# A change to a kernel

A Trainium2 kernel in raw Bass. Each change is traced through the code before it is run; then its result is given, and at the end why.

## The inputs

From the reference program:

~~~python
kernel_name = 'mk_adj_preln_d4_adj_r2_e1b605'
~~~

The reference program's inputs, by name, type and shape:

~~~text
x: float32 [128, 128, 128]
adj: float32 [128, 128]
L0_gnn_Wg0: float32 [128, 128]
L0_gnn_bg0: float32 [128]
L0_gnn_Wg1: float32 [128, 128]
L0_gnn_bg1: float32 [128]
L0_gnn_Wih: float32 [4, 512, 128]
L0_gnn_Whh: float32 [4, 512, 128]
L0_gnn_bih: float32 [4, 512]
L0_gnn_bhh: float32 [4, 512]
L1_gnn_Wqkv: float32 [128, 384]
L1_gnn_Wo: float32 [128, 128]
L2_gnn_W: float32 [3, 128, 128]
L2_gnn_bias: float32 [128]
L3_gnn_W_lin: float32 [128, 128]
L3_gnn_W_val: float32 [128, 128]
L3_gnn_a: float32 [4, 32]
L3_gnn_W_out: float32 [128, 128]
L3_gnn_src: int32 [256]
L3_gnn_dst: int32 [256]
~~~

## The kernel

This version passes the check below. Parts that the changes do not touch are left out, as marked.

~~~python
from contextlib import ExitStack
import concourse.bass as bass
from concourse import mybir
F32 = mybir.dt.float32
F32R = mybir.dt.float32r
I32 = mybir.dt.int32
ALU = mybir.AluOpType
ACT = mybir.ActivationFunctionType
AXX = mybir.AxisListType.X
P = 128
EPS = 1e-5
LOG_EPS = 1e-8
# ... lines 13 to 15 left out
I, F, G, O = range(4)
def sync_names(nc, ctx, names):
    return {n: ctx.enter_context(nc.semaphore(n)) for n in names.split()}
def four_layers(nc, x_in, adj, adjT, Wg0, bg0, Wg1, bg1, WihT, WhhT, bihT, bhhT, WqkvT, Wo, W2, bias2,
                WlvT, a_col, WoutT, src_row, src_col, dst_row, dst_col, out):
    B = x_in.shape[0]
    T = C = P
# ... lines 23 to 25 left out
    E = src_row.shape[1]
    EC = E // P
    NB = 16
    TURNS = B // NB
    with ExitStack() as ctx:
        def sb(name, shape, dt=F32):
            return ctx.enter_context(nc.sbuf_tensor(name, shape, dt))
        passed = ctx.enter_context(nc.semaphore("passed"))
        def wait_apart(eng, sem, value):
            eng.wait_ge(sem, value)
            eng.sem_inc(passed, 1)
        def scope():
            stack = ctx.enter_context(ExitStack())
            return stack, lambda name, shape, dt=F32: stack.enter_context(nc.sbuf_tensor(name, shape, dt))
        x = sb("x", [P, B, C])
        ps = ctx.enter_context(nc.psum_tensor("ps", [P, 8, 512], F32))
        ident = sb("ident", [P, P])
        ones = sb("ones", [P, P])
        w_g = sb("w_g", [P, 2, P])
        cut0 = sb("cut0", [P, P])
        add1 = sb("add1", [P, P])
        b_lstm = sb("b_lstm", [P, SKIPS * 4])
        adjT_sb = sb("adjT_sb", [P, P])
        m_qk = sb("m_qk", [P, P])
# ... lines 50 to 57 stand in the diff
        w_out = sb("w_out", [P, P])
        a_blk = sb("a_blk", [P, HEADS])
        iota_p = sb("iota_p", [P, EC])
        hot_s = sb("hot_s", [P, E])
        hot_d = sb("hot_d", [P, E], F32R)
        hot_sd = sb("hot_sd", [P, E], F32R)
# ... lines 64 to 69 left out
        half = sb("half", [P, NB])
        stats = sb("stats", [P, NB, 6])
        mv = sb("mv", [P, NB, 2])
        rstd = sb("rstd", [P, NB])
        shift = sb("shift", [P, NB])
        hn = sb("hn", [P, NB, C])
        def norm_stats(b0, k, n, done, slot=0):
            for j in range(k, k + n):
                nc.vector.bn_stats(stats[:, slot + j],
                                   x[:, bass.ds(b0 + j, 1), :].rearrange("p a c -> p (a c)")).then_inc(done, 1)
        def norm_aggr(k, n, done):
            for j in range(k, k + n):
                nc.vector.bn_aggr(mv[:, j], stats[:, j]).then_inc(done, 1)
        def norm_apply(b0, k, n, done, slot=0):
            for j in range(k, k + n):
                nc.vector.tensor_scalar(hn[:, slot + j], x[:, bass.ds(b0 + j, 1), :].rearrange("p a c -> p (a c)"),
                                        mv[:, slot + j, 0:1], rstd[:, slot + j:slot + j + 1], ALU.subtract,
                                        ALU.mult).then_inc(done, 1)
        GB = NB // 2
# ... lines 89 to 96 left out
        def make_rstd(pool, i, g):
            wait_apart(pool, sa(g, "a_aggr"), i * GB + GB)
            r = rstd[:, g * GB:(g + 1) * GB]
            nc.gpsimd.tensor_scalar(r, mv[:, g * GB:(g + 1) * GB, 1], EPS, None, ALU.add).then_inc(sa(g, "a_var"), 1)
            pool.wait_ge(sa(g, "a_var"), i + 1)
            nc.gpsimd.tensor_tensor(r, r, half[:, 0:GB], ALU.pow).then_inc(sa(g, "a_rstd"), 1)
            sh = shift[:, g * GB:(g + 1) * GB]
            nc.gpsimd.tensor_scalar(sh, mv[:, g * GB:(g + 1) * GB, 0], -1.0, None, ALU.mult).then_inc(
# ... lines 105 to 107 left out
            nc.gpsimd.tensor_tensor(sh, sh, r, ALU.mult).then_inc(sa(g, "a_shift"), 1)
        def relu_norm(act, i, g, k, n):
            if k == 0:
                act.wait_ge(sa(g, "a_shift"), i + 1)
            for j in range(g * GB + k, g * GB + k + n):
                nc.scalar.activation(hn[:, j], x[:, bass.ds(turn_start(i) + j, 1), :].rearrange("p a c -> p (a c)"),
                                     ACT.Relu, bias=shift[:, j:j + 1], scale=rstd[:, j:j + 1]).then_inc(
                                         sa(g, "a_hn"), 1)
        part0, tmp0 = scope()
        w_hi = tmp0("w_hi", [P, 2, SKIPS, 4, P], F32R)
        w_lo = tmp0("w_lo", [P, 2, SKIPS, 4, P], F32R)
# ... lines 119 to 124 stand in the diff
        b_ih = tmp("b_ih", [P, SKIPS * 4])
        b_hh = tmp("b_hh", [P, SKIPS * 4])
        adj_sb = tmp("adj_sb", [P, P])
        wqkvT = tmp("wqkvT", [P, 3, P])
        wo_sb = tmp("wo_sb", [P, P])
        adj_diag = tmp("adj_diag", [P, P])
# ... lines 131 to 145 left out
        S = sync_names(nc, ctx, "ld_e ld_x0 ld_lstm ld_w ld_x1 ld_x pool_made dve_made w_high w_low pool_link dve_link "
                                "act_link pe_srt pe_w pe_b0 pe_adj")
        with nc.Block() as block:
            @block.sync
            def _(sp):
                ends = ((ends_row[:, 0], src_row.to_broadcast([P, E])), (ends_row[:, 1], dst_row.to_broadcast([P, E])),
                        (ends_col[:, 0], src_col), (ends_col[:, 1], dst_col))
                for dst, s in ends:
                    sp.dma_start(dst, s).then_inc(S["ld_e"], 16)
                sp.dma_start(x[:, 0:NB, :], x_in[0:NB].rearrange("b t c -> t b c")).then_inc(S["ld_x0"], 16)
                for dst, s in ((w_raw[:, 0], WihT), (w_raw[:, 1], WhhT), (b_ih[:], bihT), (b_hh[:], bhhT)):
                    sp.dma_start(dst, s).then_inc(S["ld_lstm"], 16)
                for dst, s in ((adj_sb[:], adj), (adjT_sb[:], adjT), (w_g[:, 0], Wg0), (w_g[:, 1], Wg1),
# ... lines 159 to 163 left out
                    sp.dma_start(dst, s).then_inc(S["ld_w"], 16)
                for i in range(1, TURNS):
                    sp.dma_start(x[:, i * NB:(i + 1) * NB, :],
                                 x_in[i * NB:(i + 1) * NB].rearrange("b t c -> t b c")).then_inc(
# ... lines 168 to 172 left out
            def _(pool):
                n = [0]
                def link(ins):
                    n[0] += 1
                    ins.then_inc(S["pool_link"], 1)
                    pool.wait_ge(S["pool_link"], n[0])
# ... lines 179 to 182 left out
                nc.gpsimd.memset(ones[:], 1.0).then_inc(S["pool_made"], 1)
# ... lines 184 to 193 left out
                pool.wait_ge(S["w_high"], 2)
                nc.gpsimd.tensor_tensor(lo_all[1], w_all[1], hi_all[1].bitcast(F32), ALU.subtract).then_inc(
# ... lines 196 to 207 left out
            def _(dve):
                n = [0]
                def link(ins):
                    n[0] += 1
                    ins.then_inc(S["dve_link"], 1)
                    dve.wait_ge(S["dve_link"], n[0])
# ... lines 214 to 247 left out
                link(nc.vector.tensor_tensor(is_less[:, 1:E], srt[:, 0, 1:E], srt[:, 0, 0:E - 1], ALU.not_equal))
                link(nc.vector.tensor_scalar(cut_f[:, 1:E], is_less[:, 1:E], CUT, None, ALU.mult))
                link(nc.vector.tensor_copy(cut_b[:, 0:E - 1], cut_f[:, 1:E]))
                dve.wait_ge(S["ld_lstm"], n_lstm)
                link(nc.vector.tensor_tensor(b_lstm[:], b_ih[:], b_hh[:], ALU.add))
                dve.wait_ge(S["w_high"], 1)
# ... lines 254 to 264 stand in the diff
                link(nc.vector.tensor_tensor(picked[:], ps[:, 4, 0:EC * P].rearrange("p (c m) -> p c m", c=EC),
                                             hot_dT[:], ALU.mult))
                link(nc.vector.tensor_reduce(rank[:], picked[:], AXX, ALU.add))
                nc.vector.tensor_scalar(rank[:], rank[:], LOG_EPS, None, ALU.add).then_inc(S["dve_made"], 1)
                dve.wait_ge(S["pe_b0"], 1)
                link(nc.vector.tensor_tensor(add1[:], ps[:, 6, 0:P], b1_bc[:], ALU.add))
            @block.scalar
            def _(act):
                for g in range(2):
                    relu_norm(act, 0, g, 0, GB)
                act.wait_ge(S["ld_lstm"], n_lstm)
                for k in range(2):
# ... lines 277 to 282 stand in the diff
            @block.tensor
            def _(pe):
                pe.wait_ge(S["dve_made"], 1)
                for k in range(2):
                    for c in range(EC):
                        nc.tensor.matmul(ps[:, 0, k * E:(k + 1) * E], rep[:, k, c], perm[:, c],
                                         start=(c == 0), stop=(c == EC - 1))
                for r in range(EC):
                    for c in range(EC):
                        ins = nc.tensor.matmul(ps[:, 1, 2 * r:2 * r + 2], perm[:, c, r * P:(r + 1) * P],
                                               ends_colf[:, c], start=(c == 0), stop=(c == EC - 1))
# ... lines 294 to 300 stand in the diff
                    S["pe_w"], 1)
                pe.wait_ge(S["dve_made"], 2)
                for c in range(EC):
                    ins = nc.tensor.matmul(ps[:, 4, c * P:(c + 1) * P], hot_s[:, c * P:(c + 1) * P], adj_sb[:],
                                           start=True, stop=True)
# ... lines 306 to 338 left out
        def interleave(engine, parts):
            def turn(i, first, last):
                for n in range(ITEMS):
                    for do, g, behind in parts:
                        if n >= behind:
                            do(i, g, n - behind, not last, not first)
                        elif not first:
                            do(i - 1, g, n - behind + ITEMS, True, True)
# ... lines 347 to 372 left out
        def hidden(k, g):
            p, j, last, w0, w = steps[k]
# ... lines 375 to 378 left out
        with nc.Block() as block:
            @block.gpsimd
            def _(pool):
# ... lines 382 to 392 left out
            def _(dve):
# ... lines 394 to 401 left out
                def item(i, g, n, more, before):
# ... lines 403 to 429 left out
                    elif n >= STEP:
                        k = n - STEP
                        p, j, last, w0, w = steps[k]
# ... lines 433 to 459 left out
            def _(act):
# ... lines 461 to 473 left out
                def gates(i, g, n, *_):
                    k = n - STEP
                    if k >= 0:
                        p, j, last, w0, w = steps[k]
                        for m, z in enumerate(gates_of[k]):
# ... lines 479 to 481 left out
                            nc.scalar.activation(gate[:, g, z, 0:w * GB], gate_bank(g, k, m)[:, 0:w * GB],
                                                 ACT.Tanh if z == G else ACT.Sigmoid,
                                                 bias=b_lstm[:, 4 * (p - 1) + z:4 * (p - 1) + z + 1]).then_inc(
# ... lines 485 to 497 left out
            def _(pe):
                def term(g, k, m, z, src, v_hi, v_lo, start, stop, half):
                    p, _, _, _, w = steps[k]
                    dst = gate_bank(g, k, m)[:, 0:w * GB]
# ... lines 502 to 505 left out
                def input_share(i, g, n, *_):
                    k = n - STEP
                    if k >= 0 and steps[k][1] > 0:
                        p, j, _, w0, w = steps[k]
# ... lines 510 to 514 left out
                def step(i, g, k):
                    p, j, last, w0, w = steps[k]
# ... lines 517 to 586 left out
        part, tmp = scope()
        W1 = 4
        QB = NB // W1
# ... lines 590 to 592 left out
        prob = tmp("prob", [P, W1, QB, T])
        probT = tmp("probT", [P, W1, QB, T])
        nmax = tmp("nmax", [P, NB])
        rsum = tmp("rsum", [P, NB])
        rinv = tmp("rinv", [P, NB])
        S = sync_names(nc, ctx, "b_stats b_aggr b_var b_rstd b_hn b_hTp b_hT b_qp b_q b_vp b_v b_sp b_s b_max b_e b_pTp "
# ... lines 599 to 608 stand in the diff
                        elif not first:
                            stage(i - 1, what, g + W1, True, True)
            turn(0, True, False)
# ... lines 612 to 619 stand in the diff
        def bank(what, g):
            return ps[:, BANK[what][g % 2]]
        def by4(ap, n=QB):
            return ap.rearrange("p (b t) -> p b t", b=n)
        def group_rstd(pool, s, count, g):
            r = rstd[:, g * QB:(g + 1) * QB]
            wait_apart(pool, s["aggr"], count * QB + QB)
            nc.gpsimd.tensor_scalar(r, mv[:, g * QB:(g + 1) * QB, 1], EPS, None, ALU.add).then_inc(s["var"], 1)
            pool.wait_ge(s["var"], count + 1)
            nc.gpsimd.tensor_tensor(r, r, half[:, 0:QB], ALU.pow).then_inc(s["rstd"], 1)
        NORM = {n: S["b_" + n] for n in ("stats", "aggr", "var", "rstd")}
        with nc.Block() as block:
            @block.gpsimd
            def _(pool):
# ... lines 634 to 640 stand in the diff
                    count = i * W1 + g + 1
                    if what == SCORE:
                        dve.wait_ge(S["b_sp"], count)
                        nc.vector.tensor_tensor(prob[:, g], by4(bank(SCORE, g)),
                                                adj_causal[:].unsqueeze(1).to_broadcast([P, QB, T]),
                                                ALU.add).then_inc(S["b_s"], 1)
                        dve.wait_ge(S["b_s"], count)
                        nc.vector.tensor_reduce(nmax[:, g * QB:(g + 1) * QB], prob[:, g], AXX, ALU.max,
                                                negate=True).then_inc(S["b_max"], 1)
                    elif what == STATS:
                        norm_stats(turn_start(i + 1), g * QB, QB, S["b_stats"])
                        wait_apart(dve, S["b_stats"], i * NB + (g + 1) * QB)
                        norm_aggr(g * QB, QB, S["b_aggr"])
                    elif what == OUT1:
                        dve.wait_ge(S["b_e"], count)
                        nc.vector.reciprocal(rinv[:, g * QB:(g + 1) * QB], rsum[:, g * QB:(g + 1) * QB]).then_inc(
                            S["b_inv"], 1)
                        dve.wait_ge(S["b_op"], count)
                        dve.wait_ge(S["b_inv"], count)
                        for b in range(QB):
                            xs = x[:, bass.ds(i * NB + g * QB + b, 1), :].rearrange("p a c -> p (a c)")
                            ins = nc.vector.scalar_tensor_tensor(xs, bank(OUT1, g)[:, b * C:(b + 1) * C],
                                                                 rinv[:, g * QB + b:g * QB + b + 1], xs,
                                                                 ALU.mult, ALU.add)
                        ins.then_inc(S["b_o"], 1)
                    elif what == APPLY:
# ... lines 667 to 673 stand in the diff
                    act.wait_ge(sem, count)
                    nc.scalar.activation(dst, by4(src), func).then_inc(done, 1)
                def stage(i, what, g, more, before):
                    count = i * W1 + g + 1
                    if what == HT:
                        copy(S["b_hTp"], count, hT1[:, g], bank(HT, g), S["b_hT"], ACT.Relu)
                    elif what == QK:
                        copy(S["b_qp"], count, hmT[:, g], bank(QK, g), S["b_q"])
                    elif what == VAL:
                        copy(S["b_vp"], count, val[:, g], bank(VAL, g), S["b_v"])
                    elif what == EXP:
                        act.wait_ge(S["b_max"], count)
                        for b in range(QB):
                            n = g * QB + b
                            ins = nc.scalar.activation(prob[:, g, b], prob[:, g, b], ACT.Exp, bias=nmax[:, n:n + 1],
                                                       accum_out=rsum[:, n:n + 1])
# ... lines 690 to 696 stand in the diff
                    for b in range(QB):
                        ins = product(dst[:, b * T:(b + 1) * T], b)
                    ins.then_inc(done, 1)
                def stage(i, what, g, more, before):
                    count = i * W1 + g + 1
                    if what == HT:
                        if before:
                            pe.wait_ge(S["b_hn"], (count - W1) * QB)
                        four(bank(HT, g), lambda dst, b: nc.tensor.transpose(dst, hn[:, g * QB + b], ident[:]),
                             S["b_hTp"])
                    elif what == QK:
                        pe.wait_ge(S["b_hT"], count)
                        nc.tensor.matmul(bank(QK, g), m_qk[:], hT1[:, g].rearrange("p b t -> p (b t)"),
                                         start=True, stop=True).then_inc(S["b_qp"], 1)
                    elif what == VAL:
                        if before or g > 0:
                            pe.wait_ge(S["b_v"], count - 1)
                        four(bank(VAL, g), lambda dst, b: nc.tensor.matmul(dst, hT1[:, g, b], w_vo[:],
                                                                           start=True, stop=True), S["b_vp"])
                    elif what == SCORE:
                        pe.wait_ge(S["b_q"], count)
                        if before or g > 1:
                            pe.wait_ge(S["b_s"], count - 2)
                        four(bank(SCORE, g), lambda dst, b: nc.tensor.matmul(dst, hmT[:, g, b], hT1[:, g, b],
                                                                             start=True, stop=True), S["b_sp"])
                    elif what == PT:
                        pe.wait_ge(S["b_e"], count)
                        four(bank(PT, g), lambda dst, b: nc.tensor.transpose(dst, prob[:, g, b], ident[:]),
                             S["b_pTp"])
                    elif what == OUT1:
                        pe.wait_ge(S["b_pT"], count)
                        pe.wait_ge(S["b_v"], count)
                        if before or g > 1:
# ... lines 730 to 840 stand in the diff
        HB = QB // 2
        NV = 1
# ... lines 843 to 855 stand in the diff
            return ps[:, 1:3].rearrange("p a (b k c) -> p a b k c", b=2, k=2)[:, :, :, k]
        def by22(buf):
            return buf[:].rearrange("p (a b) c -> p a b c", a=2)
        with nc.Block() as block:
            def steps_of(engine, step):
# ... lines 861 to 867 left out
            def _(pool):
                def scale_and_shift(n, before):
# ... lines 870 to 873 left out
                    nc.gpsimd.tensor_scalar(rstd[:, 0:QB], mv[:, 0:QB, 1], EPS, None, ALU.add).then_inc(S["d_var"], 1)
                    nc.gpsimd.tensor_scalar(shift[:, 0:QB], mv[:, 0:QB, 0], -1.0, None, ALU.mult).then_inc(
                        S["d_nmean"], 1)
                    pool.wait_ge(S["d_var"], n + 1)
                    nc.gpsimd.tensor_tensor(rstd[:, 0:QB], rstd[:, 0:QB], half[:, 0:QB], ALU.pow).then_inc(
# ... lines 879 to 881 left out
                    nc.gpsimd.tensor_tensor(shift[:, 0:QB], shift[:, 0:QB], rstd[:, 0:QB], ALU.mult).then_inc(
# ... lines 883 to 887 left out
            def _(dve):
# ... lines 889 to 896 left out
                def normalise(n, before=True):
# ... lines 898 to 900 left out
                    for j in range(NV):
                        nc.vector.tensor_scalar(hn[:, j], x[:, bass.ds(n * QB + j, 1), :].rearrange("p a c -> p (a c)"),
                                                rstd[:, j:j + 1], shift[:, j:j + 1], ALU.mult, ALU.add).then_inc(
                                                    S["d_hnv"], 1)
                def low_hT(n):
                    dve.wait_ge(S["d_hTh"], n + 1)
                    nc.vector.scalar_tensor_tensor(hT_lo[:], by4(ps[:, 0]), 0.0, hT_hi[:].bitcast(F32),
                                                   ALU.max, ALU.subtract).then_inc(S["d_hTl"], 1)
                def step(n, before, more):
                    dve.wait_ge(S["d_xqh"], n + 1)
                    nc.vector.tensor_tensor(by22(xq_lo), part_of_x(0), by22(xq_hi).bitcast(F32),
                                            ALU.subtract).then_inc(S["d_xql"], 1)
# ... lines 913 to 920 left out
                    for k in range(2):
                        dve.wait_ge(S["d_rl"], n * 2 + k + 1)
                        nc.vector.scalar_tensor_tensor(
                            lr[:, 2 * k:2 * k + 2].rearrange("p b e -> p (b e)"), ps[:, 3 + k], SLOPE, rl[:, k],
                            ALU.mult, ALU.add).then_inc(S["d_lr"], 1)
                def add_log(n):
                    dve.wait_ge(S["d_lgp"], n + 1)
                    nc.vector.tensor_tensor(lg[:, :, bass.ds(n * GH, GH)],
                                            ps[:, 5, 0:EC * GH].rearrange("p (c m) -> p c m", c=EC),
                                            log_a[:].unsqueeze(2).to_broadcast([P, EC, GH]), ALU.add).then_inc(
# ... lines 931 to 940 left out
            def _(act):
                def relu_norm(n, before=True):
# ... lines 943 to 945 left out
                    for j in range(NV, QB):
                        nc.scalar.activation(hn[:, j], x[:, bass.ds(n * QB + j, 1), :].rearrange("p a c -> p (a c)"),
                                             ACT.Relu, bias=shift[:, j:j + 1], scale=rstd[:, j:j + 1]).then_inc(
                                                 S["d_hns"], 1)
                def high_hT(n):
                    act.wait_ge(S["d_hTp"], n + 1)
                    nc.scalar.activation(hT_hi[:], by4(ps[:, 0]), ACT.Relu).then_inc(S["d_hTh"], 1)
                def step(n, before, more):
                    act.wait_ge(S["d_xp"], n + 1)
                    nc.scalar.activation(by22(xq_hi), part_of_x(0), ACT.Copy).then_inc(S["d_xqh"], 1)
# ... lines 956 to 960 left out
                    nc.scalar.activation(xv[:, bass.ds(n * QB, QB), :].rearrange("p (k b) c -> p k b c", k=2),
                                         part_of_x(1), ACT.Copy).then_inc(S["d_xv"], 1)
                    for k in range(2):
# ... lines 964 to 966 left out
                        nc.scalar.activation(rl[:, k], ps[:, 3 + k], ACT.Relu, scale=1.0 - SLOPE).then_inc(
# ... lines 968 to 973 left out
            def _(pe):
                def transpose(n):
                    pe.wait_ge(S["d_hnv"], (n + 1) * NV)
                    pe.wait_ge(S["d_hns"], (n + 1) * (QB - NV))
                    for b in range(QB):
                        ins = nc.tensor.transpose(ps[:, 0, b * T:(b + 1) * T], hn[:, b], ident[:])
                    ins.then_inc(S["d_hTp"], 1)
# ... lines 981 to 990 left out
                def step(n, before, more):
# ... lines 992 to 995 left out
                    for b in range(QB):
                        dst = ps[:, 1 + b // 2, (b % 2) * 2 * C:(b % 2 + 1) * 2 * C]
# ... lines 998 to 1007 left out
                    for k in range(2):
                        for b in range(2):
                            dst = ps[:, 3 + k, b * E:(b + 1) * E]
                            nc.tensor.matmul(dst, xq_hi[:, 2 * k + b], hot_sd[:], start=True, stop=False)
                            ins = nc.tensor.matmul(dst, xq_lo[:, 2 * k + b], hot_sd[:], start=False, stop=True)
                        ins.then_inc(S["d_zp"], 1)
# ... lines 1014 to 1019 stand in the diff
        ex = tmp("ex", [P, EC, B * HEADS])
        att = tmp("att", [P, EC, B * HEADS])
        xv_hi = tmp("xv_hi", [P, QB * C], F32R)
        xv_lo = tmp("xv_lo", [P, QB * C], F32R)
        va = tmp("va", [P, EC, QB, C])
        y3 = tmp("y3", [P, QB, T])
        S = sync_names(nc, ctx, "e_lgTp e_fb e_m e_sub e_exp e_exTp e_ex e_denp e_inv e_att e_xvh e_xvl e_vp e_va "
                                "e_yp e_y e_op e_o e_st")
        with nc.Block() as block:
            @block.sync
            def _(sp):
                with sp.Fori(0, NG) as n:
                    sp.wait_ge(S["e_o"], n + 1)
                    sp.dma_start(out[bass.ds(n * QB, QB)].rearrange("b t c -> t b c"),
                                 x[:, bass.ds(n * QB, QB), :]).then_inc(S["e_st"], 16)
                sp.wait_ge(S["e_st"], 16 * NG)
            @block.gpsimd
            def _(pool):
                def low_values(n):
                    pool.wait_ge(S["e_xvh"], n + 1)
                    nc.gpsimd.tensor_tensor(xv_lo[:], xv[:, bass.ds(n * QB, QB), :].rearrange("p b c -> p (b c)"),
                                            xv_hi[:].bitcast(F32), ALU.subtract).then_inc(S["e_xvl"], 1)
# ... lines 1042 to 1044 left out
            def _(dve):
                for s in range(BH):
                    src = ps[:, s, 0:E]
                    dve.wait_ge(S["e_lgTp"], s + 1)
                    nc.vector.tensor_tensor_scan(fwd[:, s], cut_f[:], src, 0.0, ALU.add, ALU.max).then_inc(
# ... lines 1050 to 1055 left out
                    nc.vector.tensor_tensor(bwd[:, s], src, fwd[:, s], ALU.subtract).then_inc(S["e_sub"], 1)
# ... lines 1057 to 1060 left out
                def attention(n):
# ... lines 1062 to 1064 left out
                    nc.vector.tensor_tensor(att[:, :, cols], att[:, :, cols], ex[:, :, cols], ALU.mult).then_inc(
                        S["e_att"], 1)
                def weigh(n):
                    dve.wait_ge(S["e_att"], n + 1)
                    for k in range(2):
                        for c in range(EC):
                            if k == 0:
                                dve.wait_ge(S["e_vp"], n * EC + c + 1)
                            nc.vector.tensor_tensor(
# ... lines 1074 to 1077 left out
                                ALU.mult).then_inc(S["e_va"], 1)
                def finish(n):
                    xs = x[:, bass.ds(n * QB, QB), :]
                    dve.wait_ge(S["e_op"], n + 1)
                    nc.vector.tensor_tensor(xs, xs, by4(ps[:, 7]), ALU.add).then_inc(S["e_o"], 1)
# ... lines 1083 to 1090 left out
            def _(act):
                def high_values(n, before):
# ... lines 1093 to 1095 left out
                    nc.scalar.activation(xv_hi[:], xv[:, bass.ds(n * QB, QB), :].rearrange("p b c -> p (b c)"),
                                         ACT.Copy).then_inc(S["e_xvh"], 1)
                def copy_y(n):
                    act.wait_ge(S["e_yp"], n + 1)
                    nc.scalar.activation(y3[:], by4(ps[:, 6]), ACT.Copy).then_inc(S["e_y"], 1)
# ... lines 1101 to 1111 left out
            def _(pe):
# ... lines 1113 to 1194 left out
~~~

## The check

Each version is built for the chip and then run in the instruction-level simulator with its race detector on. The run must end, and the outputs must be finite and agree with the reference within bounds. A version can fail by a data race, a semaphore race, a deadlock, NaN or inf, wrong values, a read of memory that it has not written, or a refusal by the build. The simulator fills memory that was never written with NaN and refuses most reads of bytes that still belong to an earlier tile.

## Change 1, to the kernel above

~~~diff
--- before.py
+++ after.py
@@ -50,8 +50,9 @@
         w_vo = sb("w_vo", [P, P])
         adj_causal = sb("adj_causal", [P, P])
         adj_ul = sb("adj_ul", [P, 2, P])
-        diag_bc = sb("diag_bc", [P, P])
-        w2_sb = sb("w2_sb", [P, 3, P])
+        diag_col = sb("diag_col", [P, 1])
+        w2_hi = sb("w2_hi", [P, 3 * P], F32R)
+        w2_lo = sb("w2_lo", [P, 3 * P], F32R)
         bias2_bc = sb("bias2_bc", [P, P])
         lv_hi = sb("lv_hi", [P, 2 * P], F32R)
         lv_lo = sb("lv_lo", [P, 2 * P], F32R)
@@ -119,6 +120,7 @@
         part, tmp = scope()
         w_raw = tmp("w_raw", [P, 2, SKIPS * 4 * P])
         w_lv = tmp("w_lv", [P, 2 * P])
+        w2_sb = tmp("w2_sb", [P, 3, P])
         b0_col = tmp("b0_col", [P, 1])
         b1_bc = tmp("b1_bc", [P, P])
         b0_part = tmp("b0_part", [P, P])
@@ -254,11 +256,14 @@
                 link(nc.vector.tensor_tensor(lo_all[0], w_all[0], hi_all[0].bitcast(F32), ALU.subtract))
                 dve.wait_ge(S["w_high"], 3)
                 link(nc.vector.tensor_tensor(lv_lo[:], w_lv[:], lv_hi[:].bitcast(F32), ALU.subtract))
+                dve.wait_ge(S["w_high"], 4)
+                link(nc.vector.tensor_tensor(w2_lo[:], w2_sb[:].rearrange("p k o -> p (k o)"), w2_hi[:].bitcast(F32),
+                                             ALU.subtract))
                 dve.wait_ge(S["pe_w"], 1)
                 link(nc.vector.tensor_scalar(b0_part[:], ps[:, 5, 0:P], b0_col[:, 0:1], None, ALU.mult))
                 nc.vector.memset(is_less[:, 0:1], 0.0).then_inc(S["dve_made"], 1)
                 link(nc.vector.tensor_scalar(cut0[:], b0_part[:], -1.0, None, ALU.mult))
-                link(nc.vector.tensor_copy(diag_bc[:], ps[:, 2, 0:P]))
+                link(nc.vector.tensor_reduce(diag_col[:], adj_diag[:], AXX, ALU.add))
                 link(nc.vector.tensor_scalar(m_qk[:], ps[:, 3, 0:P], float(C) ** -0.5, None, ALU.mult))
                 link(nc.vector.tensor_copy(w_vo[:], ps[:, 3, P:2 * P]))
                 dve.wait_ge(S["pe_adj"], 1)
@@ -277,6 +282,7 @@
                     nc.scalar.activation(hi_all[k], w_all[k], ACT.Copy).then_inc(S["w_high"], 1)
                 act.wait_ge(S["ld_w"], n_w)
                 nc.scalar.activation(lv_hi[:], w_lv[:], ACT.Copy).then_inc(S["w_high"], 1)
+                nc.scalar.activation(w2_hi[:], w2_sb[:].rearrange("p k o -> p (k o)"), ACT.Copy).then_inc(S["w_high"], 1)
                 act.wait_ge(S["dve_made"], 4)
                 act.wait_ge(S["pool_made"], 2)
                 nc.scalar.activation(log_a[:], rank[:], ACT.Ln).then_inc(S["act_link"], 1)
@@ -294,7 +300,6 @@
                 ins.then_inc(S["pe_srt"], 1)
                 pe.wait_ge(S["ld_w"], n_w)
                 pe.wait_ge(S["pool_made"], 2)
-                nc.tensor.matmul(ps[:, 2, 0:P], ones[:], adj_diag[:], start=True, stop=True)
                 nc.tensor.matmul(ps[:, 5, 0:P], ones[:], adjT_sb[:], start=True, stop=True)
                 nc.tensor.matmul(ps[:, 3, 0:P], wqkvT[:, 0], wqkvT[:, 1], start=True, stop=True)
                 nc.tensor.matmul(ps[:, 3, P:2 * P], wqkvT[:, 2], wo_sb[:], start=True, stop=True).then_inc(
@@ -599,10 +604,10 @@
                                 "b_pT b_op b_inv b_o")
         HT, PT, QK, VAL, SCORE, OUT1, EXP, STATS, APPLY = range(9)
         BESIDE = [(HT, 0), (PT, 2), (QK, 0), (VAL, 0), (EXP, 1), (SCORE, 0), (STATS, 0), (OUT1, 2), (APPLY, 1)]
-        def pipeline(engine, stage):
+        def pipeline(engine, stage, beside):
             def turn(i, first, last):
                 for step in range(W1):
-                    for what, behind in BESIDE:
+                    for what, behind in beside:
                         g = step - behind
                         if g >= 0:
                             stage(i, what, g, not last, not first)
@@ -612,8 +617,8 @@
             with engine.Fori(1, TURNS - 1) as i:
                 turn(i, False, False)
             turn(TURNS - 1, False, True)
-            for step in range(max(behind for _, behind in BESIDE)):
-                for what, behind in BESIDE:
+            for step in range(max(behind for _, behind in beside)):
+                for what, behind in beside:
                     if behind > step:
                         stage(TURNS - 1, what, step - behind + W1, False, True)
         BANK = {HT: (0, 0), QK: (1, 1), VAL: (2, 2), PT: (3, 3), SCORE: (4, 5), OUT1: (6, 7)}
@@ -634,7 +639,7 @@
                 def stage(i, what, g, more, before):
                     if what == STATS:
                         group_rstd(pool, NORM, i * W1 + g, g)
-                pipeline(pool, stage)
+                pipeline(pool, stage, BESIDE)
             @block.vector
             def _(dve):
                 def stage(i, what, g, more, before):
@@ -667,7 +672,7 @@
                         dve.wait_ge(S["b_hTp"], count)
                         dve.wait_ge(S["b_rstd"], count)
                         norm_apply(turn_start(i + 1), g * QB, QB, S["b_hn"])
-                pipeline(dve, stage)
+                pipeline(dve, stage, BESIDE)
             @block.scalar
             def _(act):
                 def copy(sem, count, dst, src, done, func=ACT.Copy):
@@ -690,7 +695,7 @@
                         ins.then_inc(S["b_e"], 1)
                     elif what == PT:
                         copy(S["b_pTp"], count, probT[:, g], bank(PT, g), S["b_pT"])
-                pipeline(act, stage)
+                pipeline(act, stage, BESIDE)
             @block.tensor
             def _(pe):
                 def four(dst, product, done):
@@ -730,111 +735,127 @@
                             pe.wait_ge(S["b_o"], count - 2)
                         four(bank(OUT1, g), lambda dst, b: nc.tensor.matmul(dst, probT[:, g, b], val[:, g, b],
                                                                             start=True, stop=True), S["b_op"])
-                pipeline(pe, stage)
+                pipeline(pe, stage, BESIDE)
         part.close()
         part, tmp = scope()
-        hr = tmp("hr2", [P, NB, C])
-        z0 = tmp("z0", [P, W1, QB, T])
-        z12 = tmp("z12", [P, W1, QB, 2, T])
+        hT2_hi = tmp("hT2_hi", [P, 2, QB, T], F32R)
+        hT2_lo = tmp("hT2_lo", [P, 2, QB, T], F32R)
+        hw = tmp("hw", [P, 2, 2, QB, C])
         xb = tmp("xb", [P, NB, C])
-        S = sync_names(nc, ctx, "c_stats c_aggr c_var c_rstd c_hn c_hr c_xb c_zp c_z0 c_z12 c_op c_o")
-        NORM2 = {n: S["c_" + n] for n in ("stats", "aggr", "var", "rstd")}
-        def one_behind(engine, spread, gather):
-            def turn(i, first, last):
-                for g in range(W1):
-                    spread(i, g, not last, not first)
-                    if g > 0:
-                        gather(i, g - 1, not last, not first)
-                    elif not first:
-                        gather(i - 1, W1 - 1, True, True)
-            turn(0, True, False)
-            with engine.Fori(1, TURNS - 1) as i:
-                turn(i, False, False)
-            turn(TURNS - 1, False, True)
-            gather(TURNS - 1, W1 - 1, False, True)
+        S = sync_names(nc, ctx, "c_stats c_aggr c_var c_rstd c_nmean c_shift c_hn c_hTp c_hTh c_hTl c_wp c_hw c_xb "
+                                "c_own c_op c_o")
+        HT2, MIX, OUT2, OWN, STATS2, SCALE2, APPLY2, XB = range(8)
+        IN_TURN = [(HT2, 0), (XB, 0), (MIX, 1), (OWN, 1), (OUT2, 2), (STATS2, 0), (SCALE2, 0), (APPLY2, 1)]
+        def bank2(what, g):
+            return ps[:, {HT2: 0, OUT2: 6}[what] + g % 2]
         with nc.Block() as block:
             @block.gpsimd
             def _(pool):
-                def relu(i, g):
-                    if not (isinstance(i, int) and i == 0):
-                        wait_apart(pool, S["c_hn"], (i * W1 - W1 + g + 1) * QB)
-                    nc.gpsimd.tensor_scalar(hr[:, g * QB:(g + 1) * QB], hn[:, g * QB:(g + 1) * QB], 0.0, None,
-                                            ALU.max).then_inc(S["c_hr"], 1)
-                def spread(i, g, more, before):
-                    if before:
-                        pool.wait_ge(S["c_o"], i * W1 - W1 + g + 1)
-                    nc.gpsimd.tensor_tensor(xb[:, g * QB:(g + 1) * QB], x[:, bass.ds(i * NB + g * QB, QB), :],
-                                            bias2_bc[:].unsqueeze(1).to_broadcast([P, QB, C]),
-                                            ALU.add).then_inc(S["c_xb"], 1)
-                    if more:
-                        group_rstd(pool, NORM2, i * W1 + g, g)
-                def gather(i, g, more, before):
-                    if more:
-                        relu(i + 1, g)
-                for g in range(W1):
-                    relu(0, g)
-                one_behind(pool, spread, gather)
+                def stage(i, what, g, more, before):
+                    count = i * W1 + g
+                    if what == XB:
+                        if before:
+                            pool.wait_ge(S["c_o"], count - W1 + 1)
+                        nc.gpsimd.tensor_tensor(xb[:, g * QB:(g + 1) * QB], x[:, bass.ds(i * NB + g * QB, QB), :],
+                                                bias2_bc[:].unsqueeze(1).to_broadcast([P, QB, C]),
+                                                ALU.add).then_inc(S["c_xb"], 1)
+                    elif what == SCALE2 and more:
+                        of = slice(g * QB, (g + 1) * QB)
+                        r, sh = rstd[:, of], shift[:, of]
+                        wait_apart(pool, S["c_aggr"], count * QB + QB)
+                        if before:
+                            wait_apart(pool, S["c_hn"], (count - W1 + 1) * QB)
+                        nc.gpsimd.tensor_scalar(r, mv[:, of, 1], EPS, None, ALU.add).then_inc(S["c_var"], 1)
+                        nc.gpsimd.tensor_scalar(sh, mv[:, of, 0], -1.0, None, ALU.mult).then_inc(S["c_nmean"], 1)
+                        pool.wait_ge(S["c_var"], count + 1)
+                        nc.gpsimd.tensor_tensor(r, r, half[:, 0:QB], ALU.pow).then_inc(S["c_rstd"], 1)
+                        pool.wait_ge(S["c_nmean"], count + 1)
+                        pool.wait_ge(S["c_rstd"], count + 1)
+                        nc.gpsimd.tensor_tensor(sh, sh, r, ALU.mult).then_inc(S["c_shift"], 1)
+                pipeline(pool, stage, IN_TURN)
             @block.vector
             def _(dve):
-                def spread(i, g, more, before):
-                    dve.wait_ge(S["c_zp"], i * W1 + g + 1)
-                    nc.vector.scalar_tensor_tensor(z0[:, g], by4(ps[:, 4 * (g % 2)]), 0.0,
-                                                   diag_bc[:].unsqueeze(1).to_broadcast([P, QB, T]),
-                                                   ALU.max, ALU.mult).then_inc(S["c_z0"], 1)
-                    if more:
-                        norm_stats((i + 1) * NB, g * QB, QB, S["c_stats"])
-                def gather(i, g, more, before):
-                    dve.wait_ge(S["c_xb"], i * W1 + g + 1)
-                    dve.wait_ge(S["c_op"], i * W1 + g + 1)
-                    nc.vector.tensor_tensor(x[:, bass.ds(i * NB + g * QB, QB), :], by4(ps[:, 4 * (g % 2) + 3]),
-                                            xb[:, g * QB:(g + 1) * QB], ALU.add).then_inc(S["c_o"], 1)
-                    if more:
-                        dve.wait_ge(S["c_rstd"], i * W1 + g + 1)
-                        norm_apply((i + 1) * NB, g * QB, QB, S["c_hn"])
-                def aggr(i, g, more, before):
-                    if more:
-                        wait_apart(dve, S["c_stats"], i * NB + (g + 1) * QB)
+                def stage(i, what, g, more, before):
+                    count = i * W1 + g
+                    if what == HT2:
+                        dve.wait_ge(S["c_hTh"], count + 1)
+                        nc.vector.scalar_tensor_tensor(hT2_lo[:, g % 2], by4(bank2(HT2, g)), 0.0,
+                                                       hT2_hi[:, g % 2].bitcast(F32),
+                                                       ALU.max, ALU.subtract).then_inc(S["c_hTl"], 1)
+                    elif what == OWN:
+                        own = xb[:, g * QB:(g + 1) * QB]
+                        dve.wait_ge(S["c_xb"], count + 1)
+                        dve.wait_ge(S["c_wp"], count + 1)
+                        nc.vector.scalar_tensor_tensor(own, ps[:, 2:2 + QB, 0:C], diag_col[:], own,
+                                                       ALU.mult, ALU.add).then_inc(S["c_own"], 1)
+                    elif what == OUT2:
+                        dve.wait_ge(S["c_own"], count + 1)
+                        dve.wait_ge(S["c_op"], count + 1)
+                        nc.vector.tensor_tensor(x[:, bass.ds(i * NB + g * QB, QB), :], by4(bank2(OUT2, g)),
+                                                xb[:, g * QB:(g + 1) * QB], ALU.add).then_inc(S["c_o"], 1)
+                    elif what == STATS2 and more:
+                        norm_stats((i + 1) * NB + g * QB, 0, QB, S["c_stats"], g * QB)
+                        wait_apart(dve, S["c_stats"], count * QB + QB)
+                        if before:
+                            wait_apart(dve, S["c_shift"], count - W1 + 1)
                         norm_aggr(g * QB, QB, S["c_aggr"])
-                def spread_and_aggr(i, g, more, before):
-                    spread(i, g, more, before)
-                    aggr(i, g, more, before)
-                one_behind(dve, spread_and_aggr, gather)
+                pipeline(dve, stage, IN_TURN)
             @block.scalar
             def _(act):
-                with act.Fori(0, TURNS) as i:
-                    for g in range(W1):
-                        act.wait_ge(S["c_zp"], i * W1 + g + 1)
-                        nc.scalar.activation(z12[:, g].rearrange("p b k t -> p (b k t)").rearrange(
-                            "p (a n) -> p a n", a=2), ps[:, 4 * (g % 2) + 1:4 * (g % 2) + 3],
-                                             ACT.Copy).then_inc(S["c_z12"], 1)
+                def stage(i, what, g, more, before):
+                    count = i * W1 + g
+                    if what == HT2:
+                        act.wait_ge(S["c_hTp"], count + 1)
+                        nc.scalar.activation(hT2_hi[:, g % 2], by4(bank2(HT2, g)), ACT.Relu).then_inc(S["c_hTh"], 1)
+                    elif what == MIX:
+                        act.wait_ge(S["c_wp"], count + 1)
+                        if before or g > 1:
+                            act.wait_ge(S["c_op"], count - 1)
+                        nc.scalar.activation(hw[:, g % 2].rearrange("p k b o -> p b k o"),
+                                             ps[:, 2:2 + QB, C:3 * C].rearrange("p b (k o) -> p b k o", k=2),
+                                             ACT.Copy).then_inc(S["c_hw"], 1)
+                    elif what == APPLY2 and more:
+                        act.wait_ge(S["c_hTp"], count + 1)
+                        act.wait_ge(S["c_shift"], count + 1)
+                        for j in range(g * QB, (g + 1) * QB):
+                            nc.scalar.activation(hn[:, j],
+                                                 x[:, bass.ds((i + 1) * NB + j, 1), :].rearrange("p a c -> p (a c)"),
+                                                 ACT.Relu, bias=shift[:, j:j + 1],
+                                                 scale=rstd[:, j:j + 1]).then_inc(S["c_hn"], 1)
+                pipeline(act, stage, IN_TURN)
             @block.tensor
             def _(pe):
-                def spread(i, g, more, before):
-                    k = 4 * (g % 2)
-                    pe.wait_ge(S["c_hr"], i * W1 + g + 1)
-                    if before or g > 1:
-                        pe.wait_ge(S["c_z0"], i * W1 + g - 1)
-                        pe.wait_ge(S["c_z12"], i * W1 + g - 1)
-                    for b in range(QB):
-                        nc.tensor.transpose(ps[:, k, b * T:(b + 1) * T], hn[:, g * QB + b], ident[:])
-                    for b in range(QB):
-                        ins = nc.tensor.matmul(ps[:, k + 1 + b // 2, (b % 2) * 2 * T:(b % 2 + 1) * 2 * T],
-                                               hr[:, g * QB + b], adj_ul[:].rearrange("p k t -> p (k t)"),
-                                               start=True, stop=True)
-                    ins.then_inc(S["c_zp"], 1)
-                def gather(i, g, more, before):
-                    k = 4 * (g % 2)
-                    pe.wait_ge(S["c_z0"], i * W1 + g + 1)
-                    pe.wait_ge(S["c_z12"], i * W1 + g + 1)
-                    if before or g > 1:
-                        pe.wait_ge(S["c_o"], i * W1 + g - 1)
-                    for b in range(QB):
-                        dst = ps[:, k + 3, b * C:(b + 1) * C]
-                        nc.tensor.matmul(dst, z0[:, g, b], w2_sb[:, 0], start=True, stop=False)
-                        nc.tensor.matmul(dst, z12[:, g, b, 0], w2_sb[:, 1], start=False, stop=False)
-                        ins = nc.tensor.matmul(dst, z12[:, g, b, 1], w2_sb[:, 2], start=False, stop=True)
-                    ins.then_inc(S["c_op"], 1)
-                one_behind(pe, spread, gather)
+                def stage(i, what, g, more, before):
+                    count = i * W1 + g
+                    if what == HT2:
+                        if before:
+                            pe.wait_ge(S["c_hn"], (count - W1 + 1) * QB)
+                        if before or g > 1:
+                            pe.wait_ge(S["c_hTl"], count - 1)
+                        for b in range(QB):
+                            ins = nc.tensor.transpose(bank2(HT2, g)[:, b * T:(b + 1) * T], hn[:, g * QB + b], ident[:])
+                        ins.then_inc(S["c_hTp"], 1)
+                    elif what == MIX:
+                        pe.wait_ge(S["c_hTl"], count + 1)
+                        if before or g > 0:
+                            pe.wait_ge(S["c_hw"], count)
+                            pe.wait_ge(S["c_own"], count)
+                        for b in range(QB):
+                            dst = ps[:, 2 + b, 0:3 * C]
+                            nc.tensor.matmul(dst, hT2_hi[:, g % 2, b], w2_hi[:], start=True, stop=False)
+                            nc.tensor.matmul(dst, hT2_hi[:, g % 2, b], w2_lo[:], start=False, stop=False)
+                            ins = nc.tensor.matmul(dst, hT2_lo[:, g % 2, b], w2_hi[:], start=False, stop=True)
+                        ins.then_inc(S["c_wp"], 1)
+                    elif what == OUT2:
+                        pe.wait_ge(S["c_hw"], count + 1)
+                        if before or g > 1:
+                            pe.wait_ge(S["c_o"], count - 1)
+                        for k in range(2):
+                            ins = nc.tensor.matmul(bank2(OUT2, g), adj_ul[:, k],
+                                                   hw[:, g % 2, k].rearrange("p b o -> p (b o)"),
+                                                   start=(k == 0), stop=(k == 1))
+                        ins.then_inc(S["c_op"], 1)
+                pipeline(pe, stage, IN_TURN)
         part.close()
         part, tmp = scope()
         NG = B // QB
@@ -843,13 +864,14 @@
         GH = QB * HEADS
         BH = B * HEADS // P
         xv = tmp("xv", [P, B, C])
-        hT_hi = tmp("hT_hi", [P, QB, T], F32R)
-        hT_lo = tmp("hT_lo", [P, QB, T], F32R)
-        rl = tmp("rl", [P, 2, 512])
-        xq_hi = tmp("xq_hi", [P, QB, C], F32R)
-        xq_lo = tmp("xq_lo", [P, QB, C], F32R)
-        lr = tmp("lr", [P, QB, E])
         lg = tmp("lg", [P, EC, B * HEADS])
+        edges, edge = scope()
+        hT_hi = edge("hT_hi", [P, QB, T], F32R)
+        hT_lo = edge("hT_lo", [P, QB, T], F32R)
+        rl = edge("rl", [P, 2, 512])
+        xq_hi = edge("xq_hi", [P, QB, C], F32R)
+        xq_lo = edge("xq_lo", [P, QB, C], F32R)
+        lr = edge("lr", [P, QB, E])
         S = sync_names(nc, ctx, "d_stats d_aggr d_var d_rstd d_nmean d_shift d_hns d_hnv d_hTp d_hTh d_hTl d_xp d_xqh d_xql "
                                 "d_xv d_zp d_rl d_lr d_lgp d_lg")
         def part_of_x(k):
@@ -1014,6 +1036,7 @@
                 transpose(0)
                 steps_of(pe, step)
                 logits(NG - 1)
+        edges.close()
         fwd = tmp("fwd", [P, BH, E])
         bwd = tmp("bwd", [P, BH, E])
         expT = tmp("expT", [P, BH, E])
~~~

### Trace

1. Hunks in order.
   - Persistent buffers: `diag_bc` and `w2_sb` go; `diag_col` [P,1] and F32R `w2_hi`, `w2_lo` [P,384] come.
   - `w2_sb` moves to the prologue scope.
   - DVE prologue: `w2_lo` after `w_high` 4; a reduce gives `diag_col`.
   - ACT prologue: `w2_hi`, fourth `w_high` increment.
   - PE prologue: the matmul into bank 2 goes.
   - `pipeline` takes a `beside` list.
   - The c phase is rewritten: HT2 in banks 0/1, MIX in 2 to 5, OUT2 in 6/7, new `c_*` semaphores.
   - d phase: `hT_hi` to `lr` move to an inner scope closed before `fwd`.

2. Prologue split. ACT increments `w_high` at `hi_all[0]`, `hi_all[1]`, `lv_hi`, `w2_hi`, giving 1, 2, 3, 4. DVE waits for 3, then 4, so `w2_lo` reads a finished `w2_hi`. ACT passed `act.wait_ge(S["ld_w"], n_w)` first, so the loaded `w2_sb` is ordered for DVE too. Pool's wait for 2 keeps its meaning.

3. `diag_col`. Is `adj_diag` finished when DVE reduces it? DVE stands behind `dve.wait_ge(S["pe_w"], 1)`, and PE reaches that increment only after `pool_made` 2, the wait that guarded the removed matmul's operands. The writer of `adj_diag` is on a left-out line, but its old guard still precedes the read. The value is the row sum of a diagonal matrix, equal to the old column sum, now one number per partition t.

4. Space. Persistent change: 4 + 1536 + 1536 - 512 - 1536 = 1028 bytes, before padding. The c scope falls from 8192+8192+16384+8192 = 40960 to 4096+4096+8192+8192 = 24576 bytes. `edges.close()` releases the newest allocations while `xv` and `lg` stay; the printed e lines use none of the six released names. The total depends on B.

5. Mathematics of c. HT2 transposes `hn` to [C,T]; ACT takes Relu into `hT2_hi`, DVE takes max(ps,0) minus it. MIX gives [T,384] per b, three high/low products, 1536 bytes within one 2 KiB bank. Columns 0:128 go through `diag_col` into `xb`; columns 128:384 become `hw` as k, b, o. OUT2 sums `adj_ul[:, k]` against `hw[:, g % 2, k]`, 512 columns. That is (A_k h)W_k reordered as A_k(hW_k), with the same k pairing. For turn 0 `hn` comes from the previous phase without Relu, and Relu on the bank covers that; on later turns Relu is applied twice without effect.

6. Operands. OWN takes one PSUM tensor, one SBUF tensor and a [P,1] scalar, all from partition 0. F32R pairs with F32R in MIX, F32 with F32 in OUT2. ACT's `hw` view has partition plus three dims. Pool's new work touches only SBUF. These are legal shapes.

7. Pipeline counts. At turn 0, step 0: HT2 0, XB 0, STATS2 0, SCALE2 0. Step 1 adds MIX 0, OWN 0, APPLY2 0; step 2 adds OUT2 0. Turn 1 step 0 runs HT2 count 4, MIX and OWN 3, OUT2 2, APPLY2 3. The tail runs MIX and OWN at g=3 and OUT2 at g=2, then OUT2 at g=3; APPLY2 there has `more` False. All counts occur once in order.

8. HT2 reuse. Count 4 waits `c_hn` >= 4, met by the four increments of APPLY2 count 0. It also waits `c_hTl` >= 3, so count 2 has left bank 0; DVE itself waited for ACT's read. Can ACT overwrite `hT2_hi` slot 0 at count 2 while MIX 0 reads it? ACT waits `c_hTp` >= 3, and PE issues MIX 0 in step 1 before HT2 2 in step 2. The Trainium skill's page on TensorE says matmuls complete in program order, so MIX 0 is finished. `hT2_lo` follows through `c_hTh`.

9. MIX and OUT2 reuse. MIX count 1 waits `c_hw` >= 1 and `c_own` >= 1, so both readers of banks 2 to 5 have left. ACT writes `hw` slot 0 at count 2 after `c_op` >= 1, which is OUT2 0. OUT2 count 2 waits `c_o` >= 1 before reusing bank 6. XB count 4 waits `c_o` >= 1 before overwriting `xb`.

10. Normalisation. STATS2 calls `norm_stats((i + 1) * NB + g * QB, 0, QB, ..., g * QB)`: x index base+j, slot g*4+j, as intended. Aggregation at count 4 waits `c_shift` >= 1, so Pool has finished reading `mv` slot 0. SCALE2 count 4 waits `c_hn` >= 4, so ACT has read the old `rstd` and `shift`. The final product waits `c_nmean` and `c_rstd`. APPLY2 waits `c_hTp` of its own count before overwriting `hn`. OUT2's write of x comes after those reads through `c_hn`, HT2 and `c_op`.

11. Cycle test at middle step s. PE's HT2 s needs items s-4 and s-2; MIX s-1 needs `c_hTl` from DVE step s-1; OUT2 s-2 needs `c_hw` from ACT step s-1. ACT's MIX s-1 needs PE's MIX in the same step, placed ahead of OUT2. DVE's OUT2 s-2 needs PE's last item of step s, which waits on nothing from DVE later than step s-1. Pool's SCALE2 s needs DVE's STATS2 s, which needs only `c_shift` of s-4. There is no cycle.

12. Bank sharing. After `c_wp`, ACT reads columns C:3C of banks 2 to 5 and DVE reads 0:C of the same banks, with no wait between them. Is that a fault in this check? The bytes are disjoint and both are reads, so no value depends on their order. The Trainium skill's PSUM page does warn that on silicon ScalarE and VectorE reads of one bank and quadrant collide, with errors and wrong data. Whether this detector counts two reads as a conflict is not shown. PE's writes are ordered against both readers, by `c_wp` before and by `c_hw` and `c_own` after. The point stays an open hazard.

13. Weighing. Values, buffer reuse, counts and progress all close. The riskiest new access is the shared read of banks 2 to 5; its write side closes on `pe.wait_ge(S["c_hw"], count)` and `pe.wait_ge(S["c_own"], count)`, while the two reads remain unordered. If it fails, a reported bank conflict is the likely form. The forecast leans to a pass.

Verdict before the run: it passes the check (chance of passing: 64 in 100).

### Result

The version failed with a data race.

~~~text
PsumBankConflict: PSUM bank conflict (core 0): Activation READ(ps) and the earlier DVE READ(ps) both use PSUM bank 2, partitions 0-31, and nothing orders them: the earlier instruction is DVE instruction #1831 and engine Activation is only synchronized with DVE instructions through #1821.
Prior Instruction I-5859 : DVE TensorScalarPtr wait:S[c_wp]>=1 out=[dt.float32@xb_set:[[2048, 128], [1, 512]]] in=[dt.float32@ps_set+1024:[[4096, 128], [512, 4], [1, 128]], dt.float32@diag_col_set:[[1, 128], [1, 1]], dt.float32@xb_set:[[2048, 128], [1, 512]]] op0=AluOpType.mult reverse0=False op1=AluOpType.add reverse1=False apply_transpose=False is_tensor_scalar_addr=False is_scalar_tensor_tensor=True is_tensor_tensor_scan=False negate_second_output=False  update:S[c_own]++1
Current Instruction I-6245 : ACT Activation wait:S[c_wp]>=1 out=[dt.float32@hw_set:[[2048, 128], [128, 4], [512, 2], [1, 128]]] in=[dt.float32@ps_set+1152:[[4096, 128], [512, 4], [1, 256]], 0, 1, 0] func=ActivationFunctionType.Copy  update:S[c_hw]++1
~~~

## Trying a fix

Step 12 found this: DVE instruction #1831 (OWN) and the Activation copy both wait only for c_wp>=1 before reading bank 2. Likewise banks 3 to 5. One reader must await the other; delaying DVE on c_hw keeps the copy ahead, as OUT2's matmuls need hw.

~~~diff
--- before.py
+++ after.py
@@ -787,4 +787,5 @@
                         dve.wait_ge(S["c_xb"], count + 1)
                         dve.wait_ge(S["c_wp"], count + 1)
+                        dve.wait_ge(S["c_hw"], count + 1)
                         nc.vector.scalar_tensor_tensor(own, ps[:, 2:2 + QB, 0:C], diag_col[:], own,
                                                        ALU.mult, ALU.add).then_inc(S["c_own"], 1)
~~~

ACT now reads first and DVE second; ACT's next read follows c_wp, which PE raises only after c_own. The new edge closes no cycle: ACT's MIX needs c_wp of its item and c_op two items back, neither needing this OWN. ACT alone raises c_hw, in order, so later increments are harmless. HT2's two readers are already ordered by c_hTh. What remains is a later fault hidden in the d or e phase. Chance of passing: 88 in 100.

The patched version passed the check.

The pass confirms that ordering DVE's read after ACT's clears the conflict, and that no second fault shows; the patched version was not run on a chip. It cures the fault and gives up the overlap of the two reads. "Both wait only for c_wp>=1" is false: OWN also waits for `c_xb`. Nor "must" one reader wait: separate banks would also do. A `c_own` wait in ACT's MIX is another place, not run.

## Why change 1 failed

The Trainium skill's PSUM page gives the rule: two engines are kept apart by bank and quadrant, reads included. It measured overlapping ScalarE and VectorE reads there as `PSUM_COLLISION`, with wrong data; this kernel was not run on a chip. Before the change the banks differed: DVE read `ps[:, 4 * (g % 2)]` for `z0`, ACT `ps[:, 4 * (g % 2) + 1:4 * (g % 2) + 3]` for `z12`.

The trace in hindsight. Step 12 found the exact pair and left it as an open hazard, and step 13 named a reported bank conflict as the likely failure; the forecast still went the wrong way. The trace gave weight to disjoint bytes, though the PSUM page that it cited includes reads against reads and says to guard by bank and quadrant, not by address.

Step 12 also says "no value depends on their order". By the same page colliding reads return wrong data, so the sentence contradicts the warning beside it.

Step 9 is true, but it covers PE's writes against the two readers; reader against reader comes up in steps 12 and 13. The removed `z0` and `z12` lines, which read different banks, were not compared with the new ones. The patched version keeps the shared banks and adds the missing order with one wait in OWN.

To carry over. When a change packs products for two engines into one PSUM bank, check the readers against each other by bank and quadrant, reads included; disjoint columns and ordered writes do not separate ScalarE from VectorE.
